# A change to a kernel

A Trainium2 kernel in raw Bass. Each change is traced through the code before it is run; then its result is given, and at the end why.

## The inputs

From the reference program:

~~~python
kernel_name = 'mk_perceiver_d1_seqx_r8_81eca4'
~~~

The reference program's inputs, by name, type and shape:

~~~text
x: float32 [1, 64, 128]
ctx_768: float32 [1, 6272, 96]
L0_xattn_Wq: float32 [128, 1024]
L0_xattn_Wk: float32 [96, 1024]
L0_xattn_Wv: float32 [96, 1024]
L0_xattn_Wout: float32 [1024, 128]
L0_xattn_bout: float32 [128]
L0_attn_Wq: float32 [128, 128]
L0_attn_Wk: float32 [128, 128]
L0_attn_Wv: float32 [128, 128]
L0_attn_Wo: float32 [128, 128]
L0_attn_qn_w: float32 [8]
L0_attn_kn_w: float32 [8]
L0_ffn_Wg: float32 [128, 8]
L0_ffn_W1: float32 [8, 128, 512]
L0_ffn_b1: float32 [8, 512]
L0_ffn_W2: float32 [8, 512, 128]
L0_ffn_b2: float32 [8, 128]
L0_ffn_Ws1: float32 [128, 512]
L0_ffn_bs1: float32 [512]
L0_ffn_Ws2: float32 [512, 128]
L0_ffn_bs2: float32 [128]
~~~

## The kernel

This version passes the check below. Parts that the changes do not touch are left out, as marked.

~~~python
from contextlib import ExitStack
import concourse.bass as bass
from concourse import mybir
F32 = mybir.dt.float32
F32R = mybir.dt.float32r
BF16 = mybir.dt.bfloat16
U32 = mybir.dt.uint32
ALU = mybir.AluOpType
ACT = mybir.ActivationFunctionType
AX = mybir.AxisListType
TOK, DM = 64, 128
KEYS, CD = 6272, 96
XH, XD = 8, 128
Q = XH * TOK
QB = Q // 128
TILE = 128
TPC = 7
CHUNK = TPC * TILE
NCH = KEYS // CHUNK
SPANS = [(c,) for c in range(NCH)]
NSP = len(SPANS)
R32, RHI, RLO = 3, 4, 3
HALF = CHUNK // 2
XSCALE = 1.5 * XD ** -0.5
SH, SD = 16, 8
NE, FF = 8, 512
FC = FF // 128
EPB = 2
NB = NE // EPB
LN_EPS, RMS_EPS, W_EPS, SHARED = 1e-5, 1.1920928955078125e-07, 1e-9, 0.1
LOWEST = -3.0e38
RW1 = 3
SPLIT_SLOTS = [(1, 6)] + [(c, t) for c in range(2, 6) for t in (3, 6)]
MIDDLE_LAG = 2
WARM = 9
C_ID, C_MR, C_ML, C_MV, C_IO = 0, 128, 136, 138, 146
C_FO = 154
C_W = 282
def build(nc, x, ctx_n, ctx_t, wqk_t, wv_t, wout, bout, wqkv, wo_t, norm_w, wg, w1, w2, ws1, ws2,
          b1_rows, bs1_rows, b2_rows, consts, sel8, out):
    with ExitStack() as ctx:
        def sb(name, shape, dt=F32):
            return ctx.enter_context(nc.sbuf_tensor(name, shape, dt))
        def pb(name, shape, dt=F32):
            return ctx.enter_context(nc.psum_tensor(name, shape, dt))
        def sem(name):
            return ctx.enter_context(nc.semaphore(name))
# ... lines 48 to 51 left out
        cst = sb("cst", [128, C_W])
        ident_r = sb("ident_r", [128, 128], F32R)
        expo = sb("expo", [2 * TOK, 1])
        w2_sb = sb("w2_sb", [128, (NE + 1) * FC * DM])
        def early(start, width):
            return w2_sb[:, start:start + XH * width].rearrange("p (h c) -> p h c", h=XH)
# ... lines 58 to 60 left out
        A = early(XH * (2 * DM + 2 * CD), CD)
# ... lines 62 to 70 left out
        mx = [sb(f"mx_{p}", [128, QB]) for p in range(2)]
        m_run = [sb(f"m_run_{p}", [128, QB], F32R) for p in range(2)]
        m_row = [sb(f"m_row_{p}", [CD + 1, Q]) for p in range(2)]
        m_diff = sb("m_diff", [CD + 1, Q])
        alpha = sb("alpha", [CD + 1, Q])
        p_hi = [sb(f"p_hi_{i}", [128, Q], F32R) for i in range(3)]
        p_lo = [sb(f"p_lo_{i}", [128, Q], F32R) for i in range(3)]
        p32 = [sb(f"p32_{i}", [128, Q]) for i in range(2)]
        acc = sb("acc", [CD + 1, Q])
        st = sb("st", [2 * TOK, 6])
        mv = sb("mv", [2 * TOK, 2])
        ve = sb("ve", [2 * TOK, 1])
        vee = sb("vee", [TOK, 1])
        rstd = sb("rstd", [2 * TOK, 1])
        xn = sb("xn", [2 * TOK, DM])
        xnT = sb("xnT", [DM, 2 * TOK])
        xr = [sb(f"xr_{i}", [2 * TOK, DM]) for i in range(4)]
        x1 = sb("x1", [TOK, DM])
        rs_x = sb("rs_x", [2 * TOK, XH // 2])
        wqkv_sb = sb("wqkv_sb", [DM, 3 * DM])
        woT_sb = sb("woT_sb", [DM // 2, 2, DM])
        nw = sb("nw", [128, 2])
        wn = sb("wn", [128, 1])
        wmask = sb("wmask", [128, 2])
        sq = sb("sq", [TOK, 2 * DM])
        ms = sb("ms", [TOK, 2 * SH])
        mse = sb("mse", [TOK, 2 * SH])
        rr = sb("rr", [TOK, 2 * SH])
        qkn = sb("qkn", [TOK, 2 * DM])
        qm = sb("qm", [128, 2, TOK])
        km = sb("km", [128, 8, TOK])
        vm = sb("vm", [128, 8, 17])
        smax = sb("smax", [128, 8])
        rsum = sb("rsum", [128, 8])
        ao = sb("ao", [128, 8, 8])
        aoT = sb("aoT", [DM // 2, 2, TOK])
        x2 = sb("x2", [TOK, DM])
        wg_sb = sb("wg_sb", [DM, NE])
        w1_in = sb("w1_in", [DM, RW1, FF])
        sd = w1_in[:, 0, :].rearrange("p (g m) -> p g m", g=8)
        pe_ = w1_in[:, 1, :].rearrange("p (g m) -> p g m", g=8)
        pT = w1_in[:, 2, :].rearrange("p (g m) -> p g m", g=4)
        w1_rest = [sb(f"w1_rest_{i}", [DM, FF]) for i in range(2)]
        w1_part = [sb(f"w1_part_{i}", [DM, NE + 1, FF], BF16) for i in range(3)]
        x_part = [sb(f"x_part_{i}", [DM, TOK], BF16) for i in range(3)]
        x_rest = sb("x_rest", [DM, TOK])
        w2_hi = sb("w2_hi", [128, NE + 1, FC, DM], F32R)
# ... lines 118 to 136 left out
        dummy = sb("table_dummy", [1, 2])
        rroot = sb("rroot", [TOK, 2 * SH])
        cwT = sb("cwT", [NE + 1, TOK])
        th = w1_rest
# ... lines 141 to 144 left out
        PM = pb("PM", [128, 2, 2, 512])
        PS = pb("PS", [128, 2, 512])
        PO = pb("PO", [128, 2, 512])
# ... lines 148 to 165 left out
        s_ve = sem("variance_ready")
        s_vee = sem("scaled_epsilon_ready")
        s_pow = sem("inverse_root_ready")
        s_xn = sem("normed_ready")
        s_xnT_ps = sem("normed_transposed")
        s_xnT = sem("normed_T_ready")
# ... lines 172 to 189 left out
        s_sc = sem("scores_ready")
        s_eh = sem("probs_hi_ready")
        s_ex = sem("probs_ready")
        s_pl = sem("probs_lo_ready")
        s_vh = sem("val_hi_ready")
        s_vl = sem("val_lo_ready")
        s_wz = sem("warm_set")
        s_rs = sem("head_sums_inverted")
        s_fold = [sem("even_heads_scaled"), sem("odd_heads_scaled")]
        s_x1p = sem("x1_in_psum")
        s_rt = sem("roots_ready")
        s_dm = sem("dummy_done")
        s_pv = sem("tile_summed")
        s_am = sem("acc_scaled")
        s_cb = sem("span_combined")
        s_y = sem("heads_projected")
        s_x1 = sem("x1_copied")
        s_dve = sem("vector_step")
        s_qkv = sem("qkv_in_psum")
        s_sq = sem("squares_ready")
        s_mse = sem("mean_squares_ready")
        s_qkn = sem("qk_normed")
        s_qkT = sem("qk_transposed")
        s_qm = sem("q_masked")
        s_km = sem("k_masked")
        s_vm = sem("v_masked")
        s_ss = sem("self_scores_ready")
        s_sd = sem("self_scores_shifted")
        s_sp = sem("self_probs_ready")
        s_pt = sem("self_probs_transposed")
        s_ptc = sem("self_probs_T_ready")
        s_so = sem("self_sums_ready")
        s_ao = sem("self_out_ready")
        s_aoT = sem("self_out_transposed")
        s_aoTc = sem("self_out_T_ready")
        s_pj = sem("self_projected")
        s_x2 = sem("x2_ready")
        s_lg = sem("logits_ready")
        s_nl = sem("logit_max_ready")
        s_le = sem("logit_exp_ready")
        s_cw = sem("gates_ready")
        s_cwT = sem("gates_transposed")
        s_cwTc = sem("gates_T_ready")
        s_cwh = sem("half_gates_ready")
        s_ws2 = sem("ws2_scaled")
        s_hid = sem("hidden_ready")
        s_th = sem("tanh_ready")
        s_hs = sem("silu_ready")
        s_hh = sem("silu_hi_ready")
        s_hl = sem("silu_lo_ready")
        s_w2h = sem("w2_hi_ready")
        s_w2l = sem("w2_lo_ready")
        s_ysh = sem("shared_expert_done")
        s_ye = sem("expert_done")
        s_yt = sem("expert_taken")
        s_fin = sem("result_ready")
        s_out = sem("result_stored")
        ident = cst[:, C_ID:C_ID + 128]
        w2_of = w2_sb[:, :].rearrange("p (e f d) -> p e f d", e=NE + 1, f=FC)
        block = ctx.enter_context(nc.Block())
        Y = [PS[:, 0, 0:DM + 1], PS[:, 1, 0:DM + 1], PO[:, 1, 0:DM + 1], PO[:, 0, 0:DM + 1]]
        x1_ps = PM[:, 1, 1, 0:DM]
        y_expert = [PS[0:TOK, 1, 0:DM], PO[0:TOK, 0, 0:DM], PS[0:TOK, 0, 0:DM], PM[0:TOK, 0, 0, 0:DM]]
        y_shared = PO[0:TOK, 1, 320:320 + DM]
        max_blocks, broadcast_after = {}, {}
        for c in range(1, NCH):
            slots = [(c - 2, TPC - 1), (c - 1, 0), (c - 1, 1), (c - 1, 2)] if c >= 2 else \
                [(0, 0), (0, 1), (0, 2), (0, 3)]
            for b, slot in enumerate(slots):
                max_blocks.setdefault(slot, []).append((c, b))
            broadcast_after[(c - 1, TPC - 2)] = c
        split_at, middle_at = {}, {}
        for e, (c, t) in enumerate(SPLIT_SLOTS):
            split_at[c, t] = e
            n = TPC * c + t + MIDDLE_LAG
            middle_at[n // TPC, n % TPC] = e
        span_of = {c: s for s, span in enumerate(SPANS) for c in span}
        tiles_before = [TPC * span[0] for span in SPANS] + [TPC * NCH]
        @block.sync
        def _(sp):
            sp.dma_start(x_sb[:, :], x).then_inc(s_x, 16)
            sp.dma_start(cst[:, :], consts).then_inc(s_cst, 16)
            sp.dma_start(ctx32[0][:, :], ctx_t[:, 0, :]).then_inc(s_ct[0], 16)
# ... lines 273 to 278 left out
            sp.dma_start(val32[1][:, :, 0:CD], ctx_n[1]).then_inc(s_cv[1], 16)
            sp.dma_start(bout_b[:, :], bout.rearrange("(a n) -> a n", a=1).to_broadcast([TOK, DM])).then_inc(s_bout, 16)
            sp.dma_start(wqkv_sb[:, :], wqkv).then_inc(s_aw, 16)
            sp.dma_start(woT_sb[:, :, :], wo_t).then_inc(s_aw, 16)
            sp.dma_start(nw[:, :], norm_w).then_inc(s_aw, 16)
            sp.dma_start(wg_sb[:, :], wg).then_inc(s_fb, 16)
# ... lines 285 to 288 left out
            def load_ctx(c):
                sp.wait_ge(s_hi, c - R32 + 1)
                sp.wait_ge(s_lo, c - R32 + 1)
                sp.dma_start(ctx32[c % R32][:, :], ctx_t[:, c, :]).then_inc(s_ct[c % R32], 16)
            def load_val(c):
                sp.wait_ge(s_vh, c - 1)
                sp.wait_ge(s_vl, c - 1)
                sp.dma_start(val32[c % 2][:, :, 0:CD], ctx_n[c]).then_inc(s_cv[c % 2], 16)
            def load_w1(e):
                if e >= RW1:
                    sp.wait_ge(s_wr[0], e - RW1 + 1)
                sp.dma_start(w1_in[:, e % RW1, :], ws1 if e == NE else w1[:, e, :]).then_inc(s_w1[e % RW1], 16)
# ... lines 301 to 327 left out
            def inverse_root(n, rows=TOK):
                pool.wait_ge(s_ve, n)
                pool.tensor_tensor(rstd[0:rows, :], ve[0:rows, :], expo[0:rows, :], ALU.pow).then_inc(s_pow, 1)
# ... lines 331 to 335 left out
            def low_part(c):
                pool.wait_ge(s_hi, c + 1)
                if c >= RLO:
                    pool.wait_ge(s_sc, TPC * (c - RLO + 1))
                pool.tensor_tensor(ctx_lo[c % RLO][:, :], ctx32[c % R32][:, :],
                                   ctx_hi[c % RHI][0:CD, :].bitcast(F32), ALU.subtract).then_inc(s_lo, 1)
            def low_values(c):
                pool.wait_ge(s_vh, c + 1)
                if c >= 2:
                    pool.wait_ge(s_pv, TPC * (c - 1))
                pool.tensor_tensor(val_lo[c % 2][:, :, :], val32[c % 2][:, :, :],
                                   val_hi[c % 2][:, :, :].bitcast(F32), ALU.subtract).then_inc(s_vl, 1)
            def max_change(s):
                pool.wait_ge(s_mb, s + 1)
                if s == 0:
                    pool.wait_ge(s_dz, 3)
                    pool.wait_ge(s_ql, 1)
                if s >= 1:
                    pool.wait_ge(s_al, s)
                pool.tensor_tensor(m_diff[:, :], m_row[1 - s % 2][:, :], m_row[s % 2][:, :],
                                   ALU.subtract).then_inc(s_df, 1)
# ... lines 357 to 365 left out
            def rest_of_w1(e):
                pool.wait_ge(s_wh, e + 1)
                if e >= 2:
                    pool.wait_ge(s_wr[1], e - 1)
                pool.tensor_tensor(w1_rest[e % 2][:, :], w1_in[:, e % RW1, :], w1_part[0][:, e, :],
                                   ALU.subtract).then_inc(s_wr[0], 1)
            def low_w1(e):
                pool.wait_ge(s_wm, e + 1)
                pool.tensor_tensor(w1_part[2][:, e, :], w1_rest[e % 2][:, :], w1_part[1][:, e, :],
                                   ALU.subtract).then_inc(s_wr[1], 1)
# ... lines 376 to 387 left out
            def low_w2(e):
                pool.wait_ge(s_w2h, e + 1)
                pool.tensor_tensor(w2_lo[:, e, :, :], w2_of[:, e, :, :], w2_hi[:, e, :, :].bitcast(F32),
                                   ALU.subtract).then_inc(s_w2l, 1)
# ... lines 392 to 398 left out
        def _(act):
            act.dma_start(wqk[:, 0:4, :], wqk_t[:, 0:4, :]).then_inc(s_wqk[0], 16)
            def high_values(c):
                act.wait_ge(s_cv[c % 2], 16 * (c // 2 + 1))
                if c >= 2:
                    act.wait_ge(s_pv, TPC * (c - 1))
                act.activation(val_hi[c % 2][:, :, :], val32[c % 2][:, :, :], ACT.Copy).then_inc(s_vh, 1)
            for j in range(2):
                act.wait_ge(s_A_ps, j + 1)
                act.activation(A[:, 4 * j:4 * j + 4, :], PS[:, j, 0:4 * CD].rearrange("p (h c) -> p h c", h=4),
                               ACT.Copy, scale=XSCALE).then_inc(s_A, 1)
                act.wait_ge(s_q_ps, j + 1)
                act.activation(q_hi[0][0:CD, Q // 2 * j:Q // 2 * j + Q // 2], PO[0:CD, j, 0:Q // 2],
# ... lines 412 to 427 left out
            def max_rows(s):
                act.wait_ge(s_bc, s + 1)
                if s >= 2:
                    act.wait_ge(s_sc, tiles_before[s - 1])
                    act.wait_ge(s_df, s)
                act.activation(q_hi[s % 2][CD:CD + 1, :], PM[CD:CD + 1, 0, 0, :], ACT.Copy, scale=-1.0).then_inc(s_row, 1)
                act.activation(m_row[s % 2][:, :], PM[0:CD + 1, 0, 0, :], ACT.Copy).then_inc(s_mb, 1)
            def high_w1(e):
                act.wait_ge(s_w1[e % RW1], 16 * (e // RW1 + 1))
                act.activation(w1_part[0][:, e, :], w1_in[:, e % RW1, :], ACT.Copy).then_inc(s_wh, 1)
            def high_w2(e):
                act.activation(w2_hi[:, e, :, :], w2_of[:, e, :, :], ACT.Copy).then_inc(s_w2h, 1)
            max_rows(0)
            for c in range(NCH):
                s = span_of[c]
                for t in range(TPC):
# ... lines 444 to 453 left out
                    if t == 2 and c + 1 < NCH:
                        high_values(c + 1)
                    if (c, t) in split_at:
                        high_w1(split_at[c, t])
                    if c == NCH - 1 and t in (1, 2):
                        act.wait_ge(s_fw2, 32)
                        high_w2(t - 1)
                    if t == 3 and c == SPANS[s][0]:
                        act.wait_ge(s_df, s + 1)
                        if s >= 1:
                            act.wait_ge(s_am, s)
                        act.activation(alpha[:, :], m_diff[:, :], ACT.Exp).then_inc(s_al, 1)
            act.activation(dummy[:, 0:1], cst[0:1, 0:1], ACT.Sqrt).then_inc(s_dm, 1)
            for g in (1, 3):
                act.wait_ge(s_rs, g + 1)
                act.activation(xr[g][:, :], Y[g][:, 0:DM], ACT.Copy, scale=rs_x[:, g:g + 1]).then_inc(s_fold[1], 1)
            for e in range(2, NE - 2):
                high_w2(e)
            act.wait_ge(s_qkv, 1)
            act.activation(sq[:, :], PO[0:TOK, 0, 0:2 * DM], ACT.Square).then_inc(s_sq, 1)
            act.wait_ge(s_mse, 1)
            act.activation(rroot[:, :], mse[:, :], ACT.Sqrt).then_inc(s_rt, 1)
            act.activation(dummy[:, 1:2], cst[0:1, 0:1], ACT.Exp).then_inc(s_dm, 1)
            for j in range(2):
                act.wait_ge(s_sd, j + 1)
                act.activation(pe_[:, 4 * j:4 * j + 4, :], sd[:, 4 * j:4 * j + 4, :], ACT.Exp).then_inc(s_sp, 1)
            act.activation(w2_of[:, NE, :, :], w2_of[:, NE, :, :], ACT.Copy, scale=0.5 * SHARED).then_inc(s_ws2, 1)
            high_w2(NE - 2)
            high_w2(NE - 1)
            act.wait_ge(s_ws2, 1)
            high_w2(NE)
            act.wait_ge(s_nl, 1)
            act.activation(le[:, :], PO[0:TOK, 0, 384:384 + NE], ACT.Exp, bias=nlm[:, 0:1],
                           accum_out=ls[:, :]).then_inc(s_le, 1)
            def tanh(n, w, src):
                act.wait_ge(s_hid, n + 1)
                if n >= 2:
                    act.wait_ge(s_hs, n - 1)
                act.activation(th[n % 2][:, 0:w], src, ACT.Tanh, scale=0.5).then_inc(s_th, 1)
            def high_silu(n, w):
                act.wait_ge(s_hs, n + 1)
                act.activation(hs_hi[n][:, 0:w], hs[n % 2][:, 0:w], ACT.Copy).then_inc(s_hh, 1)
            tanh(0, FC * TOK, PS[:, 0, 0:FC * TOK])
            for b in range(NB):
                tanh(b + 1, 8 * TOK, PM[:, b // 2, b % 2, :])
                high_silu(b, FC * TOK if b == 0 else 8 * TOK)
            high_silu(NB, 8 * TOK)
        @block.vector
        def _(dve):
            steps = [0]
            def link(ins):
                steps[0] += 1
                ins.then_inc(s_dve, 1)
                dve.wait_ge(s_dve, steps[0])
            def layer_norm(n, src):
                link(dve.bn_stats(st[0:TOK, :], src))
                link(dve.bn_aggr(mv[0:TOK, :], st[0:TOK, :]))
                dve.tensor_scalar(ve[0:TOK, :], mv[0:TOK, 1:2], LN_EPS, None, ALU.add).then_inc(s_ve, 1)
                dve.wait_ge(s_pow, n)
                dve.tensor_scalar(xn[0:TOK, :], src, mv[0:TOK, 0:1], rstd[0:TOK, 0:1], ALU.subtract,
                                  ALU.mult).then_inc(s_xn, 1)
                dve.wait_ge(s_xnT_ps, n)
                dve.tensor_copy(xnT[:, 0:TOK], PO[:, 1, 0:TOK]).then_inc(s_xnT, 1)
                dve.wait_ge(s_xnT, n)
            dve.memset(warm[:, :], 0.0).then_inc(s_wz, 1)
            dve.memset(m_run[1][:, :].bitcast(F32), LOWEST).then_inc(s_dz, 1)
            dve.memset(m_row[1][:, :], LOWEST).then_inc(s_dz, 1)
            dve.memset(acc[:, :], 0.0).then_inc(s_dz, 1)
            dve.wait_ge(s_x, 16)
            layer_norm(1, x_sb[:, :])
            def high_part(c):
                dve.wait_ge(s_ct[c % R32], 16 * (c // R32 + 1))
                if c >= RHI:
                    dve.wait_ge(s_sc, TPC * (c - RHI + 1))
                dve.tensor_copy(ctx_hi[c % RHI][0:CD, :], ctx32[c % R32][:, :]).then_inc(s_hi, 1)
            def reduce_block(c, b):
                dve.wait_ge(s_mm, QB * c + b + 1)
                if b == 0 and c >= 2:
                    dve.wait_ge(s_mc, c - 1)
                dve.tensor_reduce(mx[c % 2][:, b:b + 1], PM[:, 1 - b % 2, :, 0:HALF], AX.XY, ALU.max).then_inc(s_mr, 1)
            def running_max(c):
                dve.wait_ge(s_mr, QB * (c + 1))
                if c >= 1:
                    dve.wait_ge(s_mc, c)
                if c >= 2:
                    dve.wait_ge(s_bc, sum(span[-1] <= c - 2 for span in SPANS))
                dve.tensor_tensor(m_run[c % 2][:, :], mx[c % 2][:, :], m_run[1 - c % 2][:, :].bitcast(F32),
                                  ALU.max).then_inc(s_mc, 1)
            def low_probs(n):
                dve.wait_ge(s_ex, n + 1)
                if n >= 3:
                    dve.wait_ge(s_pv, n - 2)
                dve.tensor_tensor(p_lo[n % 3][:, :], p32[n % 2][:, :], p_hi[n % 3][:, :].bitcast(F32),
                                  ALU.subtract).then_inc(s_pl, 1)
            def middle_w1(e):
                dve.wait_ge(s_wr[0], e + 1)
                dve.tensor_copy(w1_part[1][:, e, :], w1_rest[e % 2][:, :]).then_inc(s_wm, 1)
            def scale_sums(s):
                dve.wait_ge(s_al, s + 1)
                if s >= 1:
                    dve.wait_ge(s_cb, s)
                dve.tensor_tensor(acc[:, :], acc[:, :], alpha[:, :], ALU.mult).then_inc(s_am, 1)
            def add_sums(s):
                dve.wait_ge(s_am, s + 1)
                dve.wait_ge(s_pv, tiles_before[s + 1])
                dve.tensor_tensor(acc[:, :], acc[:, :], PO[0:CD + 1, s % 2, :], ALU.add).then_inc(s_cb, 1)
            dve.wait_ge(s_cst, 16)
            dve.tensor_copy(ident_r[:, :], ident).then_inc(s_idr, 1)
            high_part(0)
            dve.wait_ge(s_dz, 3)
# ... lines 564 to 566 left out
            for c in range(NCH):
# ... lines 568 to 589 left out
                if c == 1:
                    dve.wait_ge(s_bout, 16)
                    dve.tensor_tensor(xb[:, :], x_sb[:, :], bout_b[:, :], ALU.add).then_inc(s_dz, 1)
                    dve.wait_ge(s_aw, 48)
                    link(dve.tensor_tensor(wn[:, :], nw[:, 0:1], nw[:, 1:2], ALU.mult))
                    link(dve.tensor_scalar(wmask[:, :], cst[:, C_ML:C_ML + 2], wn[:, 0:1], SD ** -0.5, ALU.mult,
                                           ALU.mult))
            dve.wait_ge(s_am, NSP)
            dve.wait_ge(s_pv, TPC * NCH)
            for j in range(2):
                half, sums = (v.rearrange("p (a g t) -> p a g t", a=2, g=4)[:, :, 2 * j:2 * j + 2, :]
                              for v in (acc[:, :], PO[0:CD + 1, (NSP - 1) % 2, :]))
                dve.tensor_tensor(half, half, sums, ALU.add).then_inc(s_cb, 1)
            for g in range(XH // 2):
                dve.wait_ge(s_y, g + 1)
                dve.reciprocal(rs_x[:, g:g + 1], Y[g][:, DM:DM + 1]).then_inc(s_rs, 1)
                if g % 2 == 0:
                    dve.wait_ge(s_rs, g + 1)
                    dve.tensor_scalar(xr[g][:, :], Y[g][:, 0:DM], rs_x[:, g:g + 1], None, ALU.mult).then_inc(s_fold[0], 1)
            dve.wait_ge(s_x1p, 1)
            link(dve.bn_stats(st[:, :], x1_ps))
            link(dve.bn_aggr(mv[:, :], st[:, :]))
            dve.tensor_scalar(xn[:, :], x1_ps, mv[:, 0:1], None, ALU.subtract).then_inc(s_xn, 1)
            dve.tensor_scalar(ve[:, :], mv[:, 1:2], LN_EPS, None, ALU.add).then_inc(s_ve, 1)
            dve.wait_ge(s_ve, 2)
            dve.tensor_scalar(vee[:, :], ve[0:TOK, :], RMS_EPS, None, ALU.mult).then_inc(s_vee, 1)
            dve.tensor_copy(x1[:, :], PM[0:TOK, 1, 1, 0:DM]).then_inc(s_x1, 1)
            dve.wait_ge(s_xnT_ps, 2)
            dve.tensor_copy(xnT[:, :], PO[:, 1, 0:2 * TOK]).then_inc(s_xnT, 1)
            dve.wait_ge(s_sq, 1)
            link(dve.tensor_reduce(ms[:, :], sq[:, :].rearrange("p (g d) -> p g d", d=SD), AX.X, ALU.add))
            dve.wait_ge(s_vee, 1)
            dve.tensor_scalar(mse[:, :], ms[:, :], 1.0 / SD, vee[:, 0:1], ALU.mult, ALU.add).then_inc(s_mse, 1)
            dve.wait_ge(s_ones, 5 + RHI + 2)
            dve.wait_ge(s_pow, 2)
            dve.scalar_tensor_tensor(out=vm[:, :, 0:16], in0=PO[:, 0, 2 * DM:3 * DM].rearrange("p (g e) -> p g e", e=16),
                                     scalar=rstd[:, 0:1], in1=cst[:, C_MV:C_MV + 8, None].to_broadcast([128, 8, 16]),
                                     op0=ALU.mult, op1=ALU.mult).then_inc(s_vm, 1)
            dve.tensor_copy(vm[:, :, 16], cst[:, C_MV:C_MV + 8]).then_inc(s_vm, 1)
            dve.wait_ge(s_rt, 1)
            link(dve.reciprocal(rr[:, :], rroot[:, :]))
            dve.tensor_tensor(qkn[:, :].rearrange("p (g d) -> p g d", d=SD),
                              PO[0:TOK, 0, 0:2 * DM].rearrange("p (g d) -> p g d", d=SD),
                              rr[:, :, None].to_broadcast([TOK, 2 * SH, SD]), ALU.mult).then_inc(s_qkn, 1)
            dve.wait_ge(s_qkT, 1)
            dve.tensor_tensor(qm[:, :, :], PO[:, 1, None, 64:128].to_broadcast([128, 2, TOK]),
                              wmask[:, :, None].to_broadcast([128, 2, TOK]), ALU.mult).then_inc(s_qm, 1)
            for j in range(2):
                dve.tensor_tensor(km[:, 4 * j:4 * j + 4, :], PO[:, 1, None, 128:192].to_broadcast([128, 4, TOK]),
                                  cst[:, C_MR + 4 * j:C_MR + 4 * j + 4, None].to_broadcast([128, 4, TOK]),
                                  ALU.mult).then_inc(s_km, 1)
            dve.wait_ge(s_ss, 1)
            S = PS[:, 0, :].rearrange("p (g m) -> p g m", g=8)
            for j in range(2):
                g = slice(4 * j, 4 * j + 4)
                link(dve.tensor_reduce(smax[:, g], S[:, g, :], AX.X, ALU.max))
                dve.tensor_tensor(sd[:, g, :], S[:, g, :], smax[:, g, None].to_broadcast([128, 4, TOK]),
                                  ALU.subtract).then_inc(s_sd, 1)
            for j in range(2):
                dve.wait_ge(s_pt, j + 1)
                src = PS[:, 1, 0:256] if j == 0 else PO[:, 1, 0:256]
                dve.tensor_copy(pT[:, 2 * j:2 * j + 2, :], src.rearrange("p (g m) -> p g m", g=2)).then_inc(s_ptc, 1)
            dve.wait_ge(s_so, 1)
            O = PO[:, 0, 0:8 * 17].rearrange("p (g e) -> p g e", e=17)
            link(dve.reciprocal(rsum[:, :], O[:, :, 16]))
            for a in range(2):
                rows = slice(TOK * a, TOK * a + TOK)
                dve.tensor_tensor(ao[rows, :, :], O[rows, :, SD * a:SD * a + SD],
                                  rsum[rows, :, None].to_broadcast([TOK, 8, SD]), ALU.mult).then_inc(s_ao, 1)
            dve.wait_ge(s_aoT, 1)
            dve.tensor_copy(aoT[:, :, :], PO[0:DM // 2, 1, 192:320].rearrange("p (a t) -> p a t", a=2)).then_inc(s_aoTc, 1)
            dve.wait_ge(s_x1, 1)
            dve.wait_ge(s_pj, 1)
            dve.tensor_tensor(x2[:, :], x1[:, :], PO[0:TOK, 0, 256:384], ALU.add).then_inc(s_x2, 1)
            dve.wait_ge(s_x2, 1)
            layer_norm(3, x2[:, :])
            dve.tensor_copy(x_part[0][:, :], xnT[:, 0:TOK]).then_inc(s_xp, 1)
            dve.wait_ge(s_xp, 1)
            link(dve.tensor_tensor(x_rest[:, :], xnT[:, 0:TOK], x_part[0][:, :], ALU.subtract))
            dve.tensor_copy(x_part[1][:, :], x_rest[:, :]).then_inc(s_xp, 1)
            dve.wait_ge(s_xp, 2)
            dve.tensor_tensor(x_part[2][:, :], x_rest[:, :], x_part[1][:, :], ALU.subtract).then_inc(s_xp, 1)
            dve.wait_ge(s_lg, 1)
            dve.tensor_reduce(nlm[:, :], PO[0:TOK, 0, 384:384 + NE], AX.X, ALU.max, negate=True).then_inc(s_nl, 1)
            dve.wait_ge(s_le, 1)
            link(dve.reciprocal(lr[:, :], ls[:, :]))
            link(dve.tensor_scalar(pr[:, :], le[:, :], lr[:, 0:1], None, ALU.mult))
            link(dve.max(v8[:, :], pr[:, :]))
            dve.max_index(i8[:, :], v8[:, :], pr[:, :]).then_inc(s_dve, 1)
            steps[0] += 1
            link(dve.tensor_scalar(wsum[:, :], v8[:, 0:1], v8[:, 1:2], W_EPS, ALU.add, ALU.add))
            def silu(n, w, src):
                dve.wait_ge(s_th, n + 1)
                if n >= 2:
                    dve.wait_ge(s_hl, n - 1)
                dve.scalar_tensor_tensor(out=hs[n % 2][:, 0:w], in0=th[n % 2][:, 0:w], scalar=1.0, in1=src,
                                         op0=ALU.add, op1=ALU.mult).then_inc(s_hs, 1)
            def low_silu(n, w):
                dve.wait_ge(s_hh, n + 1)
                dve.tensor_tensor(hs_lo[n][:, 0:w], hs[n % 2][:, 0:w], hs_hi[n][:, 0:w].bitcast(F32),
                                  ALU.subtract).then_inc(s_hl, 1)
            def silu_bank(b):
                silu(b + 1, 8 * TOK, PM[:, b // 2, b % 2, :])
            link(dve.reciprocal(wr[:, :], wsum[:, :]))
            dve.tensor_copy(if8[:, :], i8[:, 0:2]).then_inc(s_dve, 1)
            steps[0] += 1
            silu(0, FC * TOK, PS[:, 0, 0:FC * TOK])
            link(dve.tensor_scalar(w2v[:, :], v8[:, 0:2], wr[:, 0:1], None, ALU.mult))
            silu_bank(0)
            dve.tensor_scalar(c1[:, :], cst[0:TOK, C_IO:C_IO + NE], if8[:, 0:1], w2v[:, 0:1], ALU.is_equal,
                              ALU.mult).then_inc(s_dve, 1)
            steps[0] += 1
            link(dve.tensor_scalar(c2[:, :], cst[0:TOK, C_IO:C_IO + NE], if8[:, 1:2], w2v[:, 1:2], ALU.is_equal,
                                   ALU.mult))
            dve.tensor_tensor(cw[:, 0:NE], c1[:, :], c2[:, :], ALU.add).then_inc(s_cw, 1)
            low_silu(0, FC * TOK)
            dve.wait_ge(s_cw, 1)
            dve.tensor_scalar(cwh[:, :], cw[:, 0:NE], 0.5, None, ALU.mult).then_inc(s_cwh, 1)
            silu_bank(1)
            low_silu(1, 8 * TOK)
            dve.wait_ge(s_cwT, 1)
            dve.tensor_copy(cwT[:, :], PO[0:NE + 1, 0, 0:TOK]).then_inc(s_cwTc, 1)
            silu_bank(2)
            low_silu(2, 8 * TOK)
            silu_bank(3)
            low_silu(3, 8 * TOK)
            def take(e):
                dve.wait_ge(s_ye, e + 1)
                dve.wait_ge(s_yt, e + 1)
                ins = dve.scalar_tensor_tensor(out=y[(e + 1) % 2][:, :], in0=y_expert[e % 4], scalar=cwh[:, e:e + 1],
                                               in1=y[e % 2][:, :], op0=ALU.mult, op1=ALU.add)
                ins.then_inc(s_fin if e == NE - 1 else s_yt, 1)
            dve.wait_ge(s_ysh, 1)
            dve.tensor_tensor(y[0][:, :], x2[:, :], y_shared, ALU.add).then_inc(s_yt, 1)
            dve.wait_ge(s_cwh, 1)
            low_silu(4, 8 * TOK)
            for e in range(NE):
                take(e)
        @block.tensor
        def _(pe):
            def transpose_normed(n, rows=TOK):
                pe.wait_ge(s_xn, n)
                pe.transpose(PO[:, 1, 0:rows], xn[0:rows, :], ident[0:rows, 0:rows]).then_inc(s_xnT_ps, 1)
            pe.wait_ge(s_wz, 1)
            for _ in range(WARM):
                pe.matmul(PM[:, 0, 0, :], warm[:, 0:128], warm[:, :], start=True, stop=True)
            pe.wait_ge(s_cst, 16)
            transpose_normed(1)
            def form_A(j):
                pe.wait_ge(s_wqk[j], 16)
                for h in range(4 * j, 4 * j + 4):
                    last = pe.matmul(PS[:, j, CD * (h % 4):CD * (h % 4) + CD], wqk[:, h, 0:DM], wqk[:, h, DM:DM + CD],
                                     start=True, stop=True)
                last.then_inc(s_A_ps, 1)
            def queries(j):
                pe.wait_ge(s_xnT, 1)
                pe.wait_ge(s_A, j + 1)
                for h in range(4):
                    last = pe.matmul(PO[0:CD, j, TOK * h:TOK * h + TOK], A[:, 4 * j + h, :], xnT[:, 0:TOK],
                                     start=True, stop=True)
                last.then_inc(s_q_ps, 1)
            form_A(0)
            queries(0)
            form_A(1)
            def keep_warm(n, bank):
                for _ in range(n):
                    pe.matmul(bank, warm[:, 0:128], warm[:, :], start=True, stop=True)
            def max_block(c, b):
                if b == 0:
                    pe.wait_ge(s_hi, c + 1)
                if b == 1 and c >= 1:
                    pe.wait_ge(s_row, c)
                    pe.wait_ge(s_mb, c)
                if QB * c + b >= 2:
                    pe.wait_ge(s_mr, QB * c + b - 1)
                for j in range(2):
                    last = pe.matmul(PM[:, 1 - b % 2, j, 0:HALF], q_hi[0][0:CD, 128 * b:128 * b + 128],
                                     ctx_hi[c % RHI][0:CD, HALF * j:HALF * j + HALF], start=True, stop=True)
                last.then_inc(s_mm, 1)
            def max_broadcast(s):
                c = SPANS[s][-1]
                pe.wait_ge(s_mc, c + 1)
                for b in range(QB):
                    last = pe.matmul(PM[:, 0, 0, 128 * b:128 * b + 128],
                                     m_run[c % 2][:, b:b + 1].to_broadcast([128, 128]), ident_r[:, :],
                                     start=True, stop=True)
                last.then_inc(s_bc, 1)
            def score(n):
                c, t = n // TPC, n % TPC
                if t == 0:
                    pe.wait_ge(s_hi, c + 1)
                    pe.wait_ge(s_lo, c + 1)
                if n >= 2:
                    pe.wait_ge(s_ex, n - 1)
                keys = slice(TILE * t, TILE * t + TILE)
                S = PS[:, n % 2, :]
                hi, lo, q = ctx_hi[c % RHI], ctx_lo[c % RLO], q_hi[span_of[c] % 2]
                pe.matmul(S, lo[:, keys], q[0:CD, :], start=True, stop=False)
                pe.matmul(S, hi[0:CD, keys], q_lo[:, :], start=False, stop=False)
                if t == 0:
                    pe.wait_ge(s_row, span_of[c] + 1)
                pe.matmul(S, hi[:, keys], q[:, :], start=False, stop=True).then_inc(s_sc, 1)
            def sum_values(n):
                c, t = n // TPC, n % TPC
                s = span_of[c]
                first, last = n == tiles_before[s], n == tiles_before[s + 1] - 1
                if t == 0:
                    pe.wait_ge(s_vh, c + 1)
# ... lines 798 to 801 left out
                O = PO[0:CD + 1, s % 2, :]
                hi, lo = val_hi[c % 2][:, t, :], val_lo[c % 2][:, t, :]
                pe.matmul(O, lo, p_hi[n % 3][:, :], start=first, stop=False)
                pe.matmul(O, hi, p_hi[n % 3][:, :], start=False, stop=False)
                pe.wait_ge(s_pl, n + 1)
                pe.matmul(O, hi, p_lo[n % 3][:, :], start=False, stop=last).then_inc(s_pv, 1)
            def form_B(j):
                for h in range(4 * j, 4 * j + 4):
                    last = pe.matmul(PS[0:CD, j, DM * (h % 4):DM * (h % 4) + DM], wvT[:, h, :], wo_x[:, h, :],
                                     start=True, stop=True)
                last.then_inc(s_B_ps, 1)
            pe.wait_ge(s_qh, 1)
            max_block(0, 0)
# ... lines 815 to 842 left out
            def biases(b):
                pe.matmul(PM[:, b // 2, b % 2, :], b1_sb[:, b, :], sel_sb[:, :], start=True, stop=False,
                          skip_group_check=True)
            def fill_pause(n):
                for _ in range(n):
                    pe.matmul(PM[:, 0, 0, :], warm[:, 0:128], warm[:, :], start=False, stop=False,
                              skip_group_check=True)
            fold = cst[:, C_FO:C_FO + 128]
            pe.wait_ge(s_mb, NSP)
            pe.wait_ge(s_mr, QB * NCH)
            pe.wait_ge(s_dz, 4)
            pe.matmul(x1_ps, fold[0:TOK, :], xb[:, :], start=True, stop=False)
            pe.wait_ge(s_fb, 80)
            biases(0)
            fill_pause(1)
            pe.wait_ge(s_ex, TPC * NCH)
            for g in range(XH // 2):
                if g % 2 == 0:
                    pe.wait_ge(s_cb, NSP + g // 2)
                for a in range(2):
                    h = g + a * XH // 2
                    last = pe.matmul(Y[g][TOK * a:TOK * a + TOK, :], acc[:, TOK * h:TOK * h + TOK], Bm[:, h, :],
                                     start=True, stop=True)
                last.then_inc(s_y, 1)
            for g in range(XH // 2):
                pe.wait_ge(s_fold[g % 2], g // 2 + 1)
                last = pe.matmul(x1_ps, fold, xr[g][:, :], start=False, stop=(g == XH // 2 - 1))
            last.then_inc(s_x1p, 1)
            biases(1)
            transpose_normed(2, 2 * TOK)
            pe.wait_ge(s_xnT, 2)
            pe.wait_ge(s_aw, 48)
            pe.matmul(PO[:, 0, 0:3 * DM], xnT[:, :], wqkv_sb[:, :], start=True, stop=True).then_inc(s_qkv, 1)
            biases(2)
            fill_pause(3)
            pe.wait_ge(s_qkn, 1)
            pe.transpose(PO[:, 1, 64:128], qkn[:, 0:DM], ident[0:TOK, 0:TOK])
            pe.transpose(PO[:, 1, 128:192], qkn[:, DM:2 * DM], ident[0:TOK, 0:TOK]).then_inc(s_qkT, 1)
            fill_pause(2)
            pe.wait_ge(s_qm, 1)
            for j in range(2):
                pe.wait_ge(s_km, j + 1)
                last = pe.matmul(PS[:, 0, 256 * j:256 * j + 256], qm[:, :, :].rearrange("p a t -> p (a t)"),
                                 km[:, 4 * j:4 * j + 4, :].rearrange("p g m -> p (g m)"), start=True, stop=True)
            last.then_inc(s_ss, 1)
            pe.wait_ge(s_x1, 1)
            biases(3)
            fill_pause(2)
            for j in range(2):
                pe.wait_ge(s_sp, j + 1)
                for g in range(2 * j, 2 * j + 2):
                    bank = PS[:, 1, :] if j == 0 else PO[:, 1, :]
                    last = pe.transpose(bank[:, 128 * (g % 2):128 * (g % 2) + 128],
                                        pe_[:, 2 * g:2 * g + 2, :].rearrange("p g m -> p (g m)"), ident)
                last.then_inc(s_pt, 1)
            pe.matmul(PS[:, 0, 0:FC * TOK], b1_sb[0:FC, NB, :], sel_sb[0:FC, 0:FC * TOK], start=True, stop=False,
                      skip_group_check=True)
            pe.wait_ge(s_vm, 2)
            pe.wait_ge(s_ptc, 2)
            for g in range(4):
                last = pe.matmul(PO[:, 0, 34 * g:34 * g + 34], pT[:, g, :],
                                 vm[:, 2 * g:2 * g + 2, :].rearrange("p g e -> p (g e)"), start=True, stop=True)
            last.then_inc(s_so, 1)
            fill_pause(2)
            pe.wait_ge(s_ao, 2)
            pe.transpose(PO[0:DM // 2, 1, 192:320], ao[:, :, :].rearrange("p g e -> p (g e)"), ident).then_inc(s_aoT, 1)
            pe.wait_ge(s_aoTc, 1)
            for a in range(2):
                last = pe.matmul(PO[0:TOK, 0, 256:384], aoT[:, a, :], woT_sb[:, a, :], start=(a == 0), stop=(a == 1))
            last.then_inc(s_pj, 1)
            fill_pause(6)
            transpose_normed(3)
            pe.wait_ge(s_xnT, 3)
            pe.matmul(PO[0:TOK, 0, 384:384 + NE], xnT[:, 0:TOK], wg_sb[:, :], start=True, stop=True).then_inc(s_lg, 1)
            pe.wait_ge(s_wh, NE + 1)
            pe.wait_ge(s_wr[1], NE + 1)
            for b in [NB] + list(range(NB)):
                count = FC if b == NB else 8
                bank = PS[:, 0, :] if b == NB else PM[:, b // 2, b % 2, :]
                for xp in range(3):
                    pe.wait_ge(s_xp, xp + 1)
                    for j in range(count):
                        e = NE if b == NB else EPB * b + j // FC
                        for wp in range(3 - xp):
                            last = pe.matmul(bank[:, TOK * j:TOK * j + TOK],
                                             w1_part[wp][:, e, 128 * (j % FC):128 * (j % FC) + 128],
                                             x_part[xp][:, :], start=False, stop=(j == count - 1 and xp == 2),
                                             skip_group_check=True)
                last.then_inc(s_hid, 1)
                if b == NB - 2:
                    pe.wait_ge(s_cw, 1)
                    pe.transpose(PO[0:NE + 1, 0, 0:TOK], cw[:, :], ident[0:TOK, 0:TOK]).then_inc(s_cwT, 1)
            def second_layer(place, n, j, e, f, first, last):
                hi, lo = hs_hi[n][:, TOK * j:TOK * j + TOK], hs_lo[n][:, TOK * j:TOK * j + TOK]
                pe.matmul(place, hi, w2_hi[:, e, f, :], start=first, stop=False)
                pe.matmul(place, hi, w2_lo[:, e, f, :], start=False, stop=False)
                return pe.matmul(place, lo, w2_hi[:, e, f, :], start=False, stop=last)
            pe.wait_ge(s_w2h, NE + 1)
            pe.wait_ge(s_w2l, NE + 1)
            pe.wait_ge(s_hl, 1)
            for f in range(FC):
                second_layer(y_shared, 0, f, NE, f, f == 0, False)
            pe.wait_ge(s_cwTc, 1)
            pe.matmul(y_shared, cwT[:, :], b2_sb[:, :], start=False, stop=True).then_inc(s_ysh, 1)
            for e in range(NE):
                b = e // EPB
# ... lines 949 to 951 left out
                for f in range(FC):
                    last = second_layer(y_expert[e % 4], b + 1, FC * (e % EPB) + f, e, f, f == 0, f == FC - 1)
                last.then_inc(s_ye, 1)
def _constants():
    import numpy as np
    c = np.zeros((128, C_W), np.float32)
    c[:, C_ID:C_ID + 128] = np.eye(128)
    r = np.arange(128)
    h = r // SD
    for g in range(8):
        c[:, C_MR + g] = h % 8 == g
# ... lines 963 to 965 left out
    c[:, C_IO:C_IO + NE] = np.arange(NE)
    c[:, C_FO:C_FO + 128] = r[:, None] % TOK == r % TOK
    sel = np.repeat(np.eye(8, dtype=np.float32), TOK, axis=1)
    return c, sel
def kernel(**inputs):
# ... lines 971 to 974 left out
    ctx = g["ctx_768"][0].reshape(NCH, TILE, TPC, CD)
    v_cols = np.arange(DM).reshape(2, 8, SD).transpose(1, 0, 2).reshape(-1)
    consts, sel = _constants()
    arrays = {
# ... lines 979 to 988 left out
        "norm_w": np.stack([np.tile(g["attn_qn_w"], SH), np.tile(g["attn_kn_w"], SH)], axis=1),
# ... lines 990 to 995 left out
        "bs1_rows": g["ffn_bs1"].reshape(FC, 128),
        "b2_rows": np.concatenate([g["ffn_b2"], g["ffn_bs2"][None]], axis=0),
        "consts": consts,
        "sel8": sel,
    }
    nc = bacc.Bacc("TRN2", target_bir_lowering=False, num_devices=1)
    sent, aps = {}, []
    for name, a in arrays.items():
        a = np.ascontiguousarray(a)
        sent[f"in_{name}"] = a
        aps.append(nc.dram_tensor(f"in_{name}", a.shape, mybir.dt.from_np(a.dtype), kind="ExternalInput").ap())
    out = nc.dram_tensor("out", (TOK, DM), F32, kind="ExternalOutput").ap()
# ... lines 1008 to 1011 left out
~~~

## The check

Each version is built for the chip and then run in the instruction-level simulator with its race detector on. The run must end, and the outputs must be finite and agree with the reference within bounds. A version can fail by a data race, a semaphore race, a deadlock, NaN or inf, wrong values, a read of memory that it has not written, or a refusal by the build. The simulator fills memory that was never written with NaN and refuses most reads of bytes that still belong to an earlier tile.

## Change 1, to the kernel above

~~~diff
--- before.py
+++ after.py
@@ -94,7 +94,6 @@
         wmask = sb("wmask", [128, 2])
         sq = sb("sq", [TOK, 2 * DM])
         ms = sb("ms", [TOK, 2 * SH])
-        mse = sb("mse", [TOK, 2 * SH])
         rr = sb("rr", [TOK, 2 * SH])
         qkn = sb("qkn", [TOK, 2 * DM])
         qm = sb("qm", [128, 2, TOK])
@@ -207,7 +206,7 @@
         s_dve = sem("vector_step")
         s_qkv = sem("qkv_in_psum")
         s_sq = sem("squares_ready")
-        s_mse = sem("mean_squares_ready")
+        s_ms = sem("square_sums_ready")
         s_qkn = sem("qk_normed")
         s_qkT = sem("qk_transposed")
         s_qm = sem("q_masked")
@@ -249,6 +248,7 @@
         block = ctx.enter_context(nc.Block())
         Y = [PS[:, 0, 0:DM + 1], PS[:, 1, 0:DM + 1], PO[:, 1, 0:DM + 1], PO[:, 0, 0:DM + 1]]
         x1_ps = PM[:, 1, 1, 0:DM]
+        x2_ps = PO[0:TOK, 0, 256:384]
         y_expert = [PS[0:TOK, 1, 0:DM], PO[0:TOK, 0, 0:DM], PS[0:TOK, 0, 0:DM], PM[0:TOK, 0, 0, 0:DM]]
         y_shared = PO[0:TOK, 1, 320:320 + DM]
         max_blocks, broadcast_after = {}, {}
@@ -471,8 +471,9 @@
                 high_w2(e)
             act.wait_ge(s_qkv, 1)
             act.activation(sq[:, :], PO[0:TOK, 0, 0:2 * DM], ACT.Square).then_inc(s_sq, 1)
-            act.wait_ge(s_mse, 1)
-            act.activation(rroot[:, :], mse[:, :], ACT.Sqrt).then_inc(s_rt, 1)
+            act.wait_ge(s_ms, 1)
+            act.wait_ge(s_vee, 1)
+            act.activation(rroot[:, :], ms[:, :], ACT.Sqrt, bias=vee[:, 0:1], scale=1.0 / SD).then_inc(s_rt, 1)
             act.activation(dummy[:, 1:2], cst[0:1, 0:1], ACT.Exp).then_inc(s_dm, 1)
             for j in range(2):
                 act.wait_ge(s_sd, j + 1)
@@ -617,9 +618,7 @@
             dve.wait_ge(s_xnT_ps, 2)
             dve.tensor_copy(xnT[:, :], PO[:, 1, 0:2 * TOK]).then_inc(s_xnT, 1)
             dve.wait_ge(s_sq, 1)
-            link(dve.tensor_reduce(ms[:, :], sq[:, :].rearrange("p (g d) -> p g d", d=SD), AX.X, ALU.add))
-            dve.wait_ge(s_vee, 1)
-            dve.tensor_scalar(mse[:, :], ms[:, :], 1.0 / SD, vee[:, 0:1], ALU.mult, ALU.add).then_inc(s_mse, 1)
+            dve.tensor_reduce(ms[:, :], sq[:, :].rearrange("p (g d) -> p g d", d=SD), AX.X, ALU.add).then_inc(s_ms, 1)
             dve.wait_ge(s_ones, 5 + RHI + 2)
             dve.wait_ge(s_pow, 2)
             dve.scalar_tensor_tensor(out=vm[:, :, 0:16], in0=PO[:, 0, 2 * DM:3 * DM].rearrange("p (g e) -> p g e", e=16),
@@ -658,17 +657,15 @@
                                   rsum[rows, :, None].to_broadcast([TOK, 8, SD]), ALU.mult).then_inc(s_ao, 1)
             dve.wait_ge(s_aoT, 1)
             dve.tensor_copy(aoT[:, :, :], PO[0:DM // 2, 1, 192:320].rearrange("p (a t) -> p a t", a=2)).then_inc(s_aoTc, 1)
-            dve.wait_ge(s_x1, 1)
             dve.wait_ge(s_pj, 1)
-            dve.tensor_tensor(x2[:, :], x1[:, :], PO[0:TOK, 0, 256:384], ALU.add).then_inc(s_x2, 1)
-            dve.wait_ge(s_x2, 1)
-            layer_norm(3, x2[:, :])
+            layer_norm(3, x2_ps)
             dve.tensor_copy(x_part[0][:, :], xnT[:, 0:TOK]).then_inc(s_xp, 1)
             dve.wait_ge(s_xp, 1)
             link(dve.tensor_tensor(x_rest[:, :], xnT[:, 0:TOK], x_part[0][:, :], ALU.subtract))
             dve.tensor_copy(x_part[1][:, :], x_rest[:, :]).then_inc(s_xp, 1)
             dve.wait_ge(s_xp, 2)
             dve.tensor_tensor(x_part[2][:, :], x_rest[:, :], x_part[1][:, :], ALU.subtract).then_inc(s_xp, 1)
+            dve.tensor_copy(x2[:, :], x2_ps).then_inc(s_x2, 1)
             dve.wait_ge(s_lg, 1)
             dve.tensor_reduce(nlm[:, :], PO[0:TOK, 0, 384:384 + NE], AX.X, ALU.max, negate=True).then_inc(s_nl, 1)
             dve.wait_ge(s_le, 1)
@@ -720,6 +717,7 @@
                                                in1=y[e % 2][:, :], op0=ALU.mult, op1=ALU.add)
                 ins.then_inc(s_fin if e == NE - 1 else s_yt, 1)
             dve.wait_ge(s_ysh, 1)
+            dve.wait_ge(s_x2, 1)
             dve.tensor_tensor(y[0][:, :], x2[:, :], y_shared, ALU.add).then_inc(s_yt, 1)
             dve.wait_ge(s_cwh, 1)
             low_silu(4, 8 * TOK)
@@ -770,8 +768,8 @@
                 c = SPANS[s][-1]
                 pe.wait_ge(s_mc, c + 1)
                 for b in range(QB):
-                    last = pe.matmul(PM[:, 0, 0, 128 * b:128 * b + 128],
-                                     m_run[c % 2][:, b:b + 1].to_broadcast([128, 128]), ident_r[:, :],
+                    last = pe.matmul(PM[0:CD + 1, 0, 0, 128 * b:128 * b + 128],
+                                     m_run[c % 2][:, b:b + 1].to_broadcast([128, CD + 1]), ident_r[:, :],
                                      start=True, stop=True)
                 last.then_inc(s_bc, 1)
             def score(n):
@@ -906,9 +904,10 @@
             fill_pause(2)
             pe.wait_ge(s_ao, 2)
             pe.transpose(PO[0:DM // 2, 1, 192:320], ao[:, :, :].rearrange("p g e -> p (g e)"), ident).then_inc(s_aoT, 1)
+            pe.matmul(x2_ps, ident[0:TOK, 0:TOK], x1[:, :], start=True, stop=False)
             pe.wait_ge(s_aoTc, 1)
             for a in range(2):
-                last = pe.matmul(PO[0:TOK, 0, 256:384], aoT[:, a, :], woT_sb[:, a, :], start=(a == 0), stop=(a == 1))
+                last = pe.matmul(x2_ps, aoT[:, a, :], woT_sb[:, a, :], start=False, stop=(a == 1))
             last.then_inc(s_pj, 1)
             fill_pause(6)
             transpose_normed(3)
~~~

### Trace

**Step 1. The hunks, in order.**
- The `mse` buffer goes ([64,32] fp32).
- Semaphore `s_mse` becomes `s_ms`.
- New name `x2_ps = PO[0:TOK, 0, 256:384]`: PO bank 0, partitions 0-63.
- ACT: `rroot` now comes from `ms` with `bias=vee[:, 0:1], scale=1.0 / SD`, after waits on `s_ms` and `s_vee`.
- DVE: the `ms` reduction increments `s_ms` directly; the `mse` op, its link and its `s_vee` wait go.
- DVE: the `x2` addition and the waits on `s_x1` and `s_x2` go; `layer_norm(3, x2_ps)` reads PSUM; a copy of `x2_ps` into `x2` is placed after `x_part[2]`.
- DVE: a wait on `s_x2` before `y[0]`.
- PE: `max_broadcast` writes 97 partitions of PM[.,0,0] instead of 128.
- PE: an identity matmul puts `x1` into `x2_ps` with `start=True`; the `woT_sb` matmuls become `start=False`.

**Step 2. Does any reader of `mse` or `s_mse` remain?** The printed uses were the DVE `tensor_scalar` and the ACT Sqrt, and both are replaced. `ms` is written by `dve.tensor_reduce(...).then_inc(s_ms, 1)`, and ACT waits for 1. `vee` is written with `.then_inc(s_vee, 1)`, earlier on DVE and independent of ACT, so no cycle appears.

The arithmetic is Sqrt(ms/8 + vee), the same as `mse` followed by Sqrt. The Trainium skill on ScalarE gives `func(scale * in + bias)` with a per-partition pointer bias; `vee` is [64,1] and `ms` is [64,32] on the same 64 partitions. The operands fit.

**Step 3. Does DVE need the removed link or `s_vee` wait?** After the reduction DVE goes to `s_ones`, `s_pow` and `vm`, which read PO bank 0, `rstd` and `cst`. None reads `ms` or `vee`. Neither buffer is rewritten later. Closed by the operand list of `vm`.

**Step 4. Does the narrower broadcast leave unread rows?** The readers of the broadcast are `PM[CD:CD + 1, 0, 0, :]` and `PM[0:CD + 1, 0, 0, :]`: row 96, and rows 0-96. Output 97 x 128, stationary [128,97], moving [128,128]: shapes agree for b = 0, 1, 2 and 3, and the last one ends at column 512, exactly the bank. `sum_values` already uses outputs of CD+1 rows in the same dtype. Rows 97-127 of that bank are later written in full by `biases(0)` with `start=True`.

**Step 5. Is `x1` ready for the identity matmul?** DVE copies `x1` with `.then_inc(s_x1, 1)`, and PE passes `pe.wait_ge(s_x1, 1)` before `biases(3)`, long before the new matmul. The two SBUF operands are `ident[0:TOK, 0:TOK]` and `x1[:, :]`, K = 64, M = 64, N = 128, both fp32.

**Step 6. Does the new `start=True` harm bank PO 0?** Columns 0:136 hold O, which DVE reads for `rsum` and `ao`. PE has passed `pe.wait_ge(s_ao, 2)` before the identity matmul, so those reads are finished. The start clears the bits of quadrants 0 and 1 in that bank and sets columns 256:384.

The two `woT_sb` matmuls then find the bits set and add. Between them PE only waits for `s_aoTc`; the transpose before them targets PO bank 1. The sum is x1 + projection. Finite and equal to the old `x2`.

**Step 7. Is layer_norm(3) ordered on the bank?** DVE waits `s_pj` 1, which the second `woT_sb` matmul raises. Then `bn_stats`, and `xn` from `x2_ps`, both read PO bank 0. Next PE writers: `fill_pause(6)` hits PM[.,0,0]; `transpose_normed(3)` hits PO bank 1 and waits `s_xn` 3. The logits matmul into PO bank 0 waits `s_xnT` 3, which DVE raises after `xn`. These reads precede it.

**Step 8. Is the later copy of `x2_ps` ordered against the logits matmul?** PE side:
`pe.wait_ge(s_xnT, 3)` then
`pe.matmul(PO[0:TOK, 0, 384:384 + NE], xnT[:, 0:TOK], wg_sb[:, :], start=True, stop=True).then_inc(s_lg, 1)`.

DVE side, after raising `s_xnT` to 3: `x_part[0]`, wait `s_xp` 1, `x_rest`, `x_part[1]`, wait `s_xp` 2, `x_part[2]`, then
`dve.tensor_copy(x2[:, :], x2_ps).then_inc(s_x2, 1)`, and only after that `dve.wait_ge(s_lg, 1)`.

The bytes differ: columns 256:384 against 384:392. The bank does not: both are PO bank 0, fp32 columns of one 2 KiB bank, partitions 0-63, quadrants 0 and 1. PE writes and DVE reads.

Does any wait order them? From the release of `s_xnT` = 3, PE needs nothing more from DVE before the logits, and DVE needs nothing from PE before the copy: `s_xp` and the link's `s_dve` are its own counters. `s_lg` comes after the copy; `s_x2` is waited for only by DVE, near the end. No path runs either way.

The Trainium skill on PSUM says that a TensorE write and a VectorE read of one bank and quadrant at once raise a collision, even on disjoint columns, and that guards must go by bank and quadrant. In the earlier text the PSUM operand was consumed by the `x2` addition before layer_norm, so the logits came after it through `s_xnT`; the move took that read past the barrier.

**Step 9. Could the few DVE steps in between count as order?** They make the copy probably later than the short logits matmul, but no semaphore says so. PE next waits `s_wh`, `s_wr[1]` and then `s_xp`, writing PS bank 0 and PM; those waits do not bound the logits from the DVE side. The access pair stays unordered.

**Step 10. Does data survive the logits start?** That start clears only bits, so columns 256:384 keep their values, and the copy would give the right `x2` if no collision occurs. Values are thus not the first symptom.

**Step 11. Remaining places.** ACT's Exp on PO bank 0 waits `s_nl`, raised by the DVE reduction that follows the copy in DVE's FIFO queue. The gate transpose into PO bank 0 waits `s_cw`, later on DVE than `s_le`. `y[0]` waits `s_x2` 1, so its read of `x2` is covered.

**Step 12. Weighing.** The arithmetic, new operands and renamed semaphore hold. One fault stands: the copy of `x2_ps` and the logits matmul share PO bank 0 in the same quadrants with no order between them. It is absent from no schedule as a missing edge, though actual overlap depends on timing. The forecast is a data race, in the form of a PSUM bank conflict; the remaining doubt is whether a check sees disjoint columns of one bank as conflicting.

Verdict before the run: it fails with a data race (chance of passing: 17 in 100).

### Result

The version failed with a data race.

~~~text
PsumBankConflict: PSUM bank conflict (core 0): DVE READ(PO) and the earlier PE WRITE(PO) both use PSUM bank 6, partitions 0-31, and nothing orders them: the earlier instruction is PE instruction #471 and engine DVE is only synchronized with PE instructions through #470.
Prior Instruction I-1915 :  PE Matmult wait:S[normed_T_ready]>=3 out=[dt.float32@PO_set+384:[[1024, 64], [1, 8]]] in=[dt.float32@wg_sb_set:[[8, 128], [1, 8]], dt.float32@xnT_set:[[128, 128], [1, 64]]] start_tensor_calc=True stop_tensor_calc=True tile_size=(128, 64) tile_position=(0, 0)  update:S[logits_ready]++1
Current Instruction I-1084 : DVE TensorCopy out=[dt.float32@x2_set:[[128, 64], [1, 128]]] in=[dt.float32@PO_set+256:[[1024, 64], [1, 128]]]  update:S[x2_ready]++1
~~~

## Trying a fix

Step 8 found this fault. PE #471, the logits write at PO+384 (I-1915), shares bank 6 with DVE's read of PO+256 (I-1084), while DVE is synchronized only through #470. The copy needs the s_lg wait before it; placing it before the maximum also orders it before ACT's Exp.

~~~diff
--- before.py
+++ after.py
@@ -666,6 +666,6 @@
             dve.wait_ge(s_xp, 2)
             dve.tensor_tensor(x_part[2][:, :], x_rest[:, :], x_part[1][:, :], ALU.subtract).then_inc(s_xp, 1)
+            dve.wait_ge(s_lg, 1)
             dve.tensor_copy(x2[:, :], x2_ps).then_inc(s_x2, 1)
-            dve.wait_ge(s_lg, 1)
             dve.tensor_reduce(nlm[:, :], PO[0:TOK, 0, 384:384 + NE], AX.X, ALU.max, negate=True).then_inc(s_nl, 1)
             dve.wait_ge(s_le, 1)
~~~

The logits complete before the copy, and their start clears written-bits but leaves columns 256:384 intact. The later Exp waits for s_nl, and the gate transpose waits for s_cw, both raised later on DVE. No wait cycle arises, because the logits need only s_xnT. The remaining risk is a hidden fault later in the run or a checker objection to reading columns whose bits were cleared; both look small. Chance of passing: 91 in 100.

The patched version passed the check.

The run confirms that the order PE logits, DVE copy, ACT's Exp passes, and that columns 256:384 survive the logits' start in the simulator; the patched version was not run on a chip. The patch cures the fault: the copy now waits for the logits matmul to complete. Its place before the maximum is not new; the failing version had it there too. "The copy needs the s_lg wait before it" is too strong: by the same chain of semaphores the copy could also stand before `layer_norm(3, x2_ps)` (not run).

## Why change 1 failed

The deciding rule is in the Trainium skill's PSUM page, and the message applies it: guard by bank and quadrant, not by address; disjoint columns still collide.

Before the change, the `x2` addition read this bank ahead of `layer_norm(3, x2[:, :])`, so the chain `s_xn`, `s_xnT_ps`, `s_xnT` put it before the logits.

On a chip (not run), an overlap would raise `PSUM_COLLISION` and can corrupt the read; whether the two overlap depends on timing.

The trace in hindsight. The forecast was right. Step 8 decided it. Step 12's doubt, whether disjoint columns of one bank count as conflicting, is settled: the message objects to columns 384:392 against 256:384. Step 10's intact values were not shown by the failing run; the patched version copies them after the logits' start and agrees with the reference in the simulator. Step 2 is false where it calls `vee` independent of ACT: `vee` comes from `x1_ps`, whose matmuls wait for `s_fold[1]`, raised by ACT; that ACT work precedes the Sqrt in ACT's queue, so its conclusion of no cycle holds.

To carry over. When a PSUM read is moved later on its engine, find what releases the next access by another engine to the same bank and any of the same quadrants, and check that the read still precedes that release or waits for that access to complete, even when the columns differ.
